# A change to a kernel

A Trainium2 kernel in Tile for eight cores. Each change is traced through the code before it is run; then its result is given, and at the end why.

## The inputs

From the reference program:

~~~python
kernel_name = 'mk_seq_postln_d1_jaxref_r4_035990'
~~~

The reference program's inputs, by name, type and shape, before any split over the cores:

~~~text
L0_attn_x: bfloat16 [16, 512, 256]
L0_attn_Wr: bfloat16 [256, 256]
L0_attn_Wk: bfloat16 [256, 256]
L0_attn_Wv: bfloat16 [256, 256]
L0_attn_Wo: bfloat16 [256, 256]
L0_attn_W1: bfloat16 [1024, 256]
L0_attn_b1: bfloat16 [1024]
L0_attn_W2: bfloat16 [256, 1024]
L0_attn_b2: bfloat16 [256]
L0_attn_ln1_g: bfloat16 [256]
L0_attn_ln1_b: bfloat16 [256]
L0_attn_ln2_g: bfloat16 [256]
L0_attn_ln2_b: bfloat16 [256]
L0_ffn_We: bfloat16 [8, 256, 256]
L0_ffn_be: bfloat16 [8, 256]
L0_ffn_Wg: bfloat16 [256, 8]
L0_ffn_bg: bfloat16 [8]
~~~

## The kernel

This version passes the check below.

~~~python
from concourse import bass, mybir
from concourse.masks import make_identity
F32 = mybir.dt.float32
BF16 = mybir.dt.bfloat16
F16 = mybir.dt.float16
U32 = mybir.dt.uint32
I32 = mybir.dt.int32
ALU = mybir.AluOpType
ACTF = mybir.ActivationFunctionType
PSUM = bass.MemoryType.PSUM
T = 512
D = 256
F = 1024
E = 8
RW = 27
HW = 36
OW = 20
SYNC = 2.0**-10
XS = 1.0 / 64
PAD = 64
EPS = 1e-5
DECAY = 0.9
def input_shard_spec():
    return {"L0_attn_x": (("core_a", "core_b", "hbm"), None, None)}
def kernel(tc, ins, outs):
    nc = tc.nc
    out = outs[0]
    x = ins["L0_attn_x"]
    def g(n):
        return ins["L0_attn_" + n]
    from contextlib import ExitStack
    with ExitStack() as es:
        cp = es.enter_context(tc.tile_pool(name="const", bufs=1))
        st = [es.enter_context(tc.tile_pool(name=f"s{s}", bufs=1)) for s in range(2)]
        pp = [es.enter_context(tc.tile_pool(name=f"ps{s}", bufs=4, space=PSUM)) for s in range(2)]
        def ps(s, shape=(128, 512), dt=F32):
            return pp[s].tile(list(shape), dt, tag="ps", name="ps")
        nc.scalar.preload_act_table_set("natural_log_exp_and_others")
        xtok = [st[s].tile([128, 4, D], BF16, name="xtok") for s in range(2)]
        nat = {n: cp.tile([128, 2, D], BF16, name="n" + n) for n in ("Wr", "Wk", "Wv", "Wo")}
        def ld_x(eng, s):
            eng.dma_start(out=xtok[s][:], in_=x[s].rearrange("(b p) d -> p b d", p=128))
        def ld_w(eng, n):
            eng.dma_start(out=nat[n][:], in_=g(n)[:, :].rearrange("(m p) d -> p m d", p=128))
        ld_x(nc.sync, 0)
        ld_w(nc.scalar, "Wr")
        ld_w(nc.gpsimd, "Wk")
        ld_w(nc.sync, "Wv")
        ld_x(nc.scalar, 1)
        ld_w(nc.sync, "Wo")
        xpb = [st[s].tile([128, 4, D], BF16, name="xpb") for s in range(2)]
        nW1 = cp.tile([128, 8, D], BF16, name="nW1")
        nc.sync.dma_start(out=nW1[:], in_=g("W1")[:, :].rearrange("(m p) d -> p m d", p=128))
        nW2 = cp.tile([128, 2, F], BF16, name="nW2")
        nc.sync.dma_start(out=nW2[:], in_=g("W2")[:, :].rearrange("(m p) f -> p m f", p=128))
        We = cp.tile([128, 2, E, D], BF16, name="We")
        for k in range(2):
            nc.sync.dma_start(out=We[:, k], in_=ins["L0_ffn_We"][:, k * 128 : (k + 1) * 128, :].rearrange("e p o -> p e o"))
        Wg = cp.tile([128, 2, E], BF16, name="Wg")
        nc.sync.dma_start(out=Wg[:], in_=ins["L0_ffn_Wg"][:, :].rearrange("(k p) e -> p k e", p=128))
        be = cp.tile([8, D], BF16, name="be")
        nc.sync.dma_start(out=be[:], in_=ins["L0_ffn_be"][:, :])
        bg = cp.tile([1, E], BF16, name="bg")
        nc.sync.dma_start(out=bg[:], in_=ins["L0_ffn_bg"][:].unsqueeze(0))
        def colvec(src, n, name, scale=1.0):
            b = cp.tile([128, n], BF16, name=name + "b")
            nc.sync.dma_start(out=b[:], in_=src[:].rearrange("(k p) -> p k", p=128))
            f = cp.tile([128, n], F32, name=name)
            nc.gpsimd.tensor_scalar(out=f[:], in0=b[:], scalar1=scale, scalar2=0.0, op0=ALU.mult, op1=ALU.add)
            return f
        g1c = colvec(g("ln1_g"), 2, "g1c", XS)
        b1c = colvec(g("ln1_b"), 2, "b1c", XS)
        fb1 = colvec(g("b1"), 8, "fb1")
        fb2 = colvec(g("b2"), 2, "fb2")
        g2r = cp.tile([128, D], BF16, name="g2r")
        nc.sync.dma_start(out=g2r[:], in_=g("ln2_g")[:].partition_broadcast(128))
        b2r = cp.tile([128, D], BF16, name="b2r")
        nc.sync.dma_start(out=b2r[:], in_=g("ln2_b")[:].partition_broadcast(128))
        for s in range(2):
            nc.sync.dma_start(out=xpb[s][:], in_=x[s].rearrange("(p b) d -> p b d", b=4))
        idb = cp.tile([128, 128], BF16, name="idb")
        make_identity(nc, idb[:])
        idf = cp.tile([128, 128], F32, name="idf")
        nc.gpsimd.tensor_copy(out=idf[:], in_=idb[:])
        ones1 = cp.tile([1, 128], BF16, name="ones1")
        nc.gpsimd.memset(ones1[:], 1.0)
        decay = cp.tile([128, T], F32, name="decay")
        nc.gpsimd.memset(decay[:], DECAY)
        EX = cp.tile([128, 128], BF16, name="EX")
        nc.gpsimd.tensor_scalar(out=EX[:], in0=idb[:], scalar1=1.0 / XS, scalar2=0.0, op0=ALU.mult, op1=ALU.add)
        epsc = cp.tile([128, 1], F32, name="epsc")
        nc.gpsimd.memset(epsc[:], EPS)
        oneb = cp.tile([128, 1], BF16, name="oneb")
        nc.gpsimd.memset(oneb[:], 1.0)
        iota = cp.tile([128, E], F32, name="iota")
        for e in range(E):
            nc.gpsimd.memset(iota[:, e : e + 1], float(e))
        sel = cp.tile([8, E, 128], BF16, name="sel")
        nc.gpsimd.tensor_copy(out=sel[:], in_=idb[0:8, 0:8].unsqueeze(2).to_broadcast([8, 8, 128]))
        def views(s):
            v = {}
            def raw(name, nbytes):
                return st[s].tile([128, nbytes // 4], F32, name=name)
            bigA, bigB, c8 = raw("bigA", 18432), raw("bigB", 16384), raw("c8", 8192)
            tokA, x3t, xt = raw("tokA", 4096), raw("x3t", 4608), raw("xt", 2048)
            v["X1"] = bigA[:, 0 : 6 * 18 * 32].rearrange("p (m c l) -> p m c l", m=6, l=32)
            v["X2"] = bigA[:].rearrange("p (m c l) -> p m c l", m=8, l=32)
            v["xs"] = bigA[:, 0:4096].bitcast(BF16).rearrange("p (k e t) -> p k e t", k=2, e=E)
            v["W1"] = bigB[:, 0 : 6 * T].rearrange("p (m c l) -> p m c l", m=6, l=32)
            v["W2"] = bigB[:].rearrange("p (m c l) -> p m c l", m=8, l=32)
            v["Gb"] = bigB[:, 0:2048].bitcast(BF16).rearrange("p (e t) -> p e t", e=E)
            v["every"] = [c8[:].bitcast(BF16).rearrange("p (r f) -> p r f", r=8), bigB[:, 2048:4096].bitcast(BF16).rearrange("p (r f) -> p r f", r=8)]
            v["hk"] = c8[:, 0 : 2 * T].rearrange("p (k t) -> p k t", k=2)
            v["s1"] = c8[:].bitcast(BF16).rearrange("p (f t) -> p f t", f=8)
            v["x1n"] = v["t3"] = tokA[:].rearrange("p (b d) -> p b d", b=4)
            v["X3"] = x3t[:].rearrange("p (m c l) -> p m c l", m=2, l=16)
            v["x3"] = x3t[:, 0:1024].rearrange("p (b d) -> p b d", b=4)
            v["xT"] = v["xh"] = xt[:].bitcast(BF16).rearrange("p (k t) -> p k t", k=2)
            v["xl"] = st[s].tile([128, 2, T], BF16, name="xl")[:]
            v["mine"] = st[s].tile([128, 4, D], BF16, name="mine")[:]
            v["W3"] = st[s].tile([128, 2, T // 16, 16], F32, name="W3")[:]
            v["y"] = st[s].tile([128, 2, T], F16, name="y")[:]
            v["sk"] = st[s].tile([128, T], BF16, name="sk")[:]
            v["x1h"] = st[s].tile([128, 2, T], F16, name="x1h")[:]
            v["s2"] = st[s].tile([128, 2, T], BF16, name="s2")[:]
            v["xb"] = st[s].tile([128, 4, D], F32, name="xb")[:]
            small = {}
            def sm(name, shape, dt=F32):
                if name not in small:
                    small[name] = st[s].tile(list(shape), dt, name=name)
                return small[name]
            v["sm"] = sm
            return v
        V = [views(s) for s in range(2)]
        dms = cp.tile([128, 6], F32, name="dms")
        WT = {}
        def evac(i, out, in_):
            if i % 2 == 0:
                nc.vector.tensor_copy(out=out, in_=in_)
            else:
                nc.scalar.copy(out=out, in_=in_)
        def tr_x(s):
            p = ps(s, (128, 2, T), BF16)
            for k in range(2):
                for b in range(4):
                    nc.tensor.transpose(p[:, k, b * 128 : (b + 1) * 128], xtok[s][:, b, k * 128 : (k + 1) * 128], idb[:])
            for k in range(2):
                evac(k, V[s]["xT"][:, k], p[:, k])
        def tr_w(n, s, i, dt=BF16):
            t = cp.tile([128, 2, D], dt, name="T" + n)
            p = ps(s, (128, 2, D), BF16)
            for k in range(2):
                for m in range(2):
                    nc.tensor.transpose(p[:, k, m * 128 : (m + 1) * 128], nat[n][:, m, k * 128 : (k + 1) * 128], idb[:])
            evac(i, t[:], p[:])
            WT[n] = t
        def lif(s, ph, X, Wt, m, L, W, serial, post):
            C = T // L
            sm = V[s]["sm"]
            v, wt, v0 = (sm(n + ph, [128, m, C]) for n in ("v", "wt", "v0"))
            def drive(q):
                return X[:, :, q // L : q // L + C, q % L]
            def reset(out, w):
                nc.vector.scalar_tensor_tensor(out=out, in0=w, scalar=2.0, in1=w, op0=ALU.is_lt, op1=ALU.mult)
            def charge(out, v, x):
                nc.vector.scalar_tensor_tensor(out=out, in0=v, scalar=0.5, in1=x, op0=ALU.mult, op1=ALU.add)
            if serial:
                for t in range(T):
                    w = Wt[:, :, t // L, t % L]
                    xt = X[:, :, (PAD + t) // L, t % L]
                    if t == 0:
                        nc.vector.tensor_copy(out=w, in_=xt)
                    else:
                        reset(v[:, :, 0], Wt[:, :, (t - 1) // L, (t - 1) % L])
                        charge(w, v[:, :, 0], xt)
                post()
                return
            for j in range(1, W + L):
                wp = drive(PAD - W) if j == 1 else (wt[:] if j <= W else Wt[:, :, :, j - 1 - W])
                vv = v0 if j == W else v
                reset(vv[:], wp)
                charge(wt[:] if j < W else Wt[:, :, :, j - W], vv[:], drive(PAD - W + j))
            post()
            ve = sm("ve" + ph, [128, m, C + 1])
            nc.gpsimd.memset(ve[:, :, 0:1], 0.0)
            reset(ve[:, :, 1:], Wt[:, :, :, L - 1])
            nc.vector.tensor_tensor(out=v[:], in0=v0[:], in1=ve[:, :, 0:C], op=ALU.subtract)
            d = s * 3 + int(ph) - 1
            nc.vector.tensor_reduce(out=dms[:, d : d + 1], in_=v[:], op=ALU.max, axis=mybir.AxisListType.XY, apply_absolute_value=True)
        def rstd_of(s, mv, tag, want_nm=True):
            n = mv.shape[1]
            sm = V[s]["sm"]
            r = sm("r" + tag, [128, n])
            ln = sm("ln" + tag, [128, n])
            nc.scalar.activation(out=ln[:], in_=mv[:, :, 1], func=ACTF.Ln, bias=epsc[:], scale=1.0)
            nc.scalar.activation(out=r[:], in_=ln[:], func=ACTF.Exp, scale=-0.5)
            if not want_nm:
                return r, None
            nm = sm("nm" + tag, [128, n])
            nc.vector.scalar_tensor_tensor(out=nm[:], in0=mv[:, :, 0], scalar=-1.0, in1=r[:], op0=ALU.mult, op1=ALU.mult)
            return r, nm
        def stats(s, zs, tag):
            bs = V[s]["sm"]("bs" + tag, [128, 4, 6])
            mv = V[s]["sm"]("mv" + tag, [128, 4, 2])
            for b in range(4):
                nc.vector.bn_stats(out=bs[:, b], in_=zs[b])
                nc.vector.bn_aggr(out=mv[:, b], in_=bs[:, b])
            return mv
        def normalize(b, out, z, mv, r, nm):
            if b % 2:
                nc.scalar.activation(out=out, in_=z, func=ACTF.Identity, scale=r[:, b : b + 1], bias=nm[:, b : b + 1])
            else:
                nc.vector.tensor_scalar(out=out, in0=z, scalar1=mv[:, b, 0:1], scalar2=r[:, b : b + 1], op0=ALU.subtract, op1=ALU.mult)
        def zbanks(s):
            banks = [ps(s), ps(s)]
            return banks, [banks[b // 2][:, (b % 2) * D : (b % 2 + 1) * D] for b in range(4)]
        def add_T(zs, t, ident, first, last, step=1):
            for b in range(4):
                for k in range(2):
                    nc.tensor.matmul(
                        zs[b][:, k * 128 : (k + 1) * 128], lhsT=t[:, k, b * 128 : (b + 1) * 128] if step == 1 else t[:, k, b::4], rhs=ident[:],
                        start=(first and b % 2 == 0 and k == 0), stop=(last and b % 2 == 1 and k == 1), skip_group_check=True,
                    )
        def drive_evac(i, X, f, L, p, scale, bias):
            o = X[:, f, PAD // L :, :]
            pi = p[:].rearrange("p (c l) -> p c l", l=L)
            if i % 2:
                nc.scalar.activation(out=o, in_=pi, func=ACTF.Identity, bias=bias, scale=scale)
            else:
                nc.vector.tensor_scalar(out=o, in0=pi, scalar1=scale, scalar2=bias, op0=ALU.mult, op1=ALU.add)
        def drive1(s):
            X = V[s]["X1"]
            nc.gpsimd.memset(X[:, :, 0 : PAD // 32, :], 0.0)
            for i, n in enumerate(("Wr", "Wk", "Wv")):
                for m in range(2):
                    p = ps(s)
                    for k in range(2):
                        nc.tensor.matmul(p[:], lhsT=WT[n][:, k, m * 128 : (m + 1) * 128], rhs=V[s]["xT"][:, k, :], start=(k == 0), stop=(k == 1))
                    evac(m, X[:, i * 2 + m, 2:, :], p[:].rearrange("p (c l) -> p c l", l=32))
        def body(s, serial):
            v = V[s]
            y, x1h = v["y"], v["x1h"]
            def post1():
                fl = lambda m: v["W1"][:, m].rearrange("p c l -> p (c l)")
                kv, h = v["hk"][:, 0], v["hk"][:, 1]
                for k in range(2):
                    nc.vector.tensor_scalar(out=v["sk"], in0=fl(2 + k), scalar1=2.0, scalar2=None, op0=ALU.is_ge)
                    nc.vector.scalar_tensor_tensor(out=kv, in0=fl(4 + k), scalar=2.0, in1=v["sk"], op0=ALU.is_ge, op1=ALU.mult)
                    nc.vector.tensor_tensor_scan(out=h, data0=decay[:], data1=kv, initial=0.0, op0=ALU.mult, op1=ALU.add)
                    nc.vector.scalar_tensor_tensor(out=y[:, k], in0=fl(k), scalar=2.0, in1=h, op0=ALU.is_ge, op1=ALU.mult)
            lif(s, "1", v["X1"], v["W1"], 6, 32, RW, serial, post1)
            yield
            banks, zs = zbanks(s)
            add_T(zs, v["xT"], idb, True, False)
            for b in range(4):
                for k in range(2):
                    nc.tensor.matmul(zs[b], lhsT=y[:, k, b * 128 : (b + 1) * 128], rhs=WT["Wo"][:, k, :], start=False, stop=(k == 1 and b % 2 == 1), skip_group_check=True)
            mv = stats(s, zs, "1")
            r, nm = rstd_of(s, mv, "1")
            x1n = v["x1n"]
            for b in range(4):
                normalize(b, x1n[:, b], zs[b], mv, r, nm)
            for k in range(2):
                p = ps(s)
                for b in range(4):
                    nc.tensor.transpose(p[:, b * 128 : (b + 1) * 128], x1n[:, b, k * 128 : (k + 1) * 128], idf[:])
                if k:
                    nc.scalar.activation(out=x1h[:, k], in_=p[:], func=ACTF.Identity, scale=g1c[:, k : k + 1], bias=b1c[:, k : k + 1])
                else:
                    nc.vector.tensor_scalar(out=x1h[:, k], in0=p[:], scalar1=g1c[:, k : k + 1], scalar2=b1c[:, k : k + 1], op0=ALU.mult, op1=ALU.add)
            X = v["X2"]
            nc.gpsimd.memset(X[:, :, 0 : PAD // 32, :], 0.0)
            for f in range(8):
                p = ps(s)
                for k in range(2):
                    nc.tensor.matmul(p[:], lhsT=W1T[:, k, f * 128 : (f + 1) * 128], rhs=x1h[:, k, :], start=(k == 0), stop=(k == 1))
                drive_evac(f, X, f, 32, p, 1.0 / XS, fb1[:, f : f + 1])
            def post2():
                for f in range(8):
                    nc.vector.tensor_scalar(out=v["s1"][:, f], in0=v["W2"][:, f].rearrange("p c l -> p (c l)"), scalar1=2.0, scalar2=None, op0=ALU.is_ge)
            lif(s, "2", X, v["W2"], 8, 32, HW, serial, post2)
            yield
            X = v["X3"]
            nc.gpsimd.memset(X[:, :, 0 : PAD // 16, :], 0.0)
            for m in range(2):
                p = ps(s)
                for f in range(8):
                    nc.tensor.matmul(p[:], lhsT=W2T[:, f, m * 128 : (m + 1) * 128], rhs=v["s1"][:, f, :], start=(f == 0), stop=(f == 7))
                drive_evac(m, X, m, 16, p, 1.0, fb2[:, m : m + 1])
            def post3():
                for m in range(2):
                    nc.vector.tensor_scalar(out=v["s2"][:, m], in0=v["W3"][:, m].rearrange("p c l -> p (c l)"), scalar1=2.0, scalar2=None, op0=ALU.is_ge)
            lif(s, "3", X, v["W3"], 2, 16, OW, serial, post3)
        def lockstep(gens):
            gens = list(gens)
            while gens:
                gens = [t for t in gens if next(t, "end") != "end"]
        tr_x(0)
        tr_w("Wr", 0, 0)
        tr_w("Wk", 1, 1)
        tr_w("Wv", 0, 0)
        drive1(0)
        tr_x(1)
        drive1(1)
        tr_w("Wo", 0, 1)
        W1T = cp.tile([128, 2, F], BF16, name="W1T")
        for k in range(2):
            p = ps(1, (128, F), BF16)
            for m in range(8):
                nc.tensor.transpose(p[:, m * 128 : (m + 1) * 128], nW1[:, m, k * 128 : (k + 1) * 128], idb[:])
            nc.scalar.copy(out=W1T[:, k, :], in_=p[:])
        W2T = cp.tile([128, 8, D], BF16, name="W2T")
        for h in range(2):
            p = ps(1, (128, 4, D), BF16)
            for f in range(4):
                for m in range(2):
                    ff = h * 4 + f
                    nc.tensor.transpose(p[:, f, m * 128 : (m + 1) * 128], nW2[:, m, ff * 128 : (ff + 1) * 128], idb[:])
            nc.scalar.copy(out=W2T[:, h * 4 : (h + 1) * 4, :], in_=p[:])
        for s in range(2):
            for b in range(4):
                nc.gpsimd.tensor_tensor(out=V[s]["xb"][:, b], in0=xpb[s][:, b], in1=b2r[:], op=ALU.add)
        def tail(s):
            sm = V[s]["sm"]
            t3, x3, xh, xl = (V[s][n] for n in ("t3", "x3", "xh", "xl"))
            banks, zs = zbanks(s)
            add_T(zs, V[s]["x1h"], EX, True, False, 4)
            add_T(zs, V[s]["s2"], idb, False, True, 4)
            mv = stats(s, zs, "2")
            r, nm = rstd_of(s, mv, "2", False)
            yield
            for b in range(4):
                nc.vector.scalar_tensor_tensor(out=t3[:, b], in0=zs[b], scalar=mv[:, b, 0:1], in1=g2r[:], op0=ALU.subtract, op1=ALU.mult)
            for b in range(4):
                nc.vector.scalar_tensor_tensor(out=t3[:, b], in0=t3[:, b], scalar=r[:, b : b + 1], in1=V[s]["xb"][:, b], op0=ALU.mult, op1=ALU.add)
            mv = stats(s, [t3[:, b] for b in range(4)], "3")
            r, nm = rstd_of(s, mv, "3")
            yield
            for b in range(4):
                normalize(b, x3[:, b], t3[:, b], mv, r, nm)
            yield
            for k in range(2):
                p = ps(s)
                for b in range(4):
                    nc.tensor.transpose(p[:, b * 128 : (b + 1) * 128], x3[:, b, k * 128 : (k + 1) * 128], idf[:])
                nc.scalar.copy(out=xh[:, k], in_=p[:])
                nc.vector.tensor_tensor(out=xl[:, k], in0=p[:], in1=xh[:, k], op=ALU.subtract)
            yield
            lp = ps(s, (128, 4, E))
            for b in range(4):
                tok = slice(b * 128, (b + 1) * 128)
                for i, xx in enumerate((xh, xl)):
                    for k in range(2):
                        nc.tensor.matmul(lp[:, b], lhsT=xx[:, k, tok], rhs=Wg[:, k, :], start=(i == 0 and k == 0), stop=False)
                nc.tensor.matmul(lp[:, b], lhsT=ones1[:], rhs=bg[:], start=False, stop=True)
            lg = sm("lg", [128, 4, E])
            nc.vector.tensor_copy(out=lg[:], in_=lp[:])
            mx, ix = sm("mx", [128, 4, 8]), sm("ix", [128, 4, 8], U32)
            for b in range(4):
                nc.vector.max(out=mx[:, b], in_=lg[:, b])
            dd, ee = sm("dd", [128, 4]), sm("ee", [128, 4])
            nc.vector.tensor_tensor(out=dd[:], in0=mx[:, :, 1], in1=mx[:, :, 0], op=ALU.subtract)
            nc.scalar.activation(out=ee[:], in_=dd[:], func=ACTF.Exp)
            for b in range(4):
                nc.vector.max_index(out=ix[:, b], in_max=mx[:, b], in_values=lg[:, b])
            yield
            ixf = sm("ixf", [128, 4, 2])
            nc.vector.tensor_copy(out=ixf[:], in_=ix[:, :, 0:2])
            G = sm("G", [128, 2, 4, E])
            for i in range(2):
                nc.vector.tensor_tensor(out=G[:, i], in0=iota[:].unsqueeze(1).to_broadcast([128, 4, E]), in1=ixf[:, :, i : i + 1].to_broadcast([128, 4, E]), op=ALU.is_equal)
            gt, den = sm("gt", [128, 4, 2]), sm("den", [128, 4])
            nc.vector.tensor_scalar(out=den[:], in0=ee[:], scalar1=1.0, scalar2=None, op0=ALU.add)
            nc.vector.reciprocal(out=gt[:, :, 0], in_=den[:])
            nc.vector.tensor_tensor(out=gt[:, :, 1], in0=gt[:, :, 0], in1=ee[:], op=ALU.mult)
            for i in range(2):
                nc.vector.tensor_tensor(out=G[:, i], in0=G[:, i], in1=gt[:, :, i : i + 1].to_broadcast([128, 4, E]), op=ALU.mult)
            nc.vector.tensor_tensor(out=G[:, 0], in0=G[:, 0], in1=G[:, 1], op=ALU.add)
            p = ps(s, (8, 512))
            for b in range(4):
                nc.tensor.transpose(p[:, b * 128 : (b + 1) * 128], G[:, 0, b, :], idf[:])
            GT = sm("GT", [8, T], BF16)
            nc.scalar.copy(out=GT[:], in_=p[:])
            yield
            Gb, xs = V[s]["Gb"], V[s]["xs"]
            for e in range(E):
                p = ps(s)
                nc.tensor.matmul(p[:], lhsT=sel[:, e, :], rhs=GT[:], start=True, stop=True)
                nc.scalar.copy(out=Gb[:, e, :], in_=p[:])
                for k in range(2):
                    eng = nc.gpsimd if (k == 1 and e % 3 == 2) else nc.vector
                    eng.tensor_tensor(out=xs[:, k, e, :], in0=xh[:, k, :], in1=Gb[:, e, :], op=ALU.mult)
            yield
            if "z4" not in V[s]:
                V[s]["z4"] = zbanks(s)
            zs = V[s]["z4"][1]
            add_T(zs, xh, idb, True, False)
            add_T(zs, xl, idb, False, False)
            for b in range(4):
                tok = slice(b * 128, (b + 1) * 128)
                nc.tensor.matmul(zs[b], lhsT=GT[:, tok], rhs=be[:], start=False, stop=False, skip_group_check=True)
                for e in range(E):
                    for k in range(2):
                        nc.tensor.matmul(zs[b], lhsT=xs[:, k, e, tok], rhs=We[:, k, e, :], start=False, stop=(e == 7 and k == 1 and b % 2 == 1), skip_group_check=True)
        def norm4(s, h):
            sm = V[s]["sm"]
            zs, mine = V[s]["z4"][1], V[s]["mine"]
            bs, mv = sm(f"bs4{h}", [128, 2, 6]), sm(f"mv4{h}", [128, 2, 2])
            for i in range(2):
                nc.vector.bn_stats(out=bs[:, i], in_=zs[2 * h + i])
                nc.vector.bn_aggr(out=mv[:, i], in_=bs[:, i])
            r, nm = rstd_of(s, mv, f"4{h}")
            for i in range(2):
                normalize(i, mine[:, 2 * h + i], zs[2 * h + i], mv, r, nm)
        o = out[:, :, :].rearrange("(r s) (p b) d -> s p r (b d)", s=2, p=128)
        def gather(s, h):
            ev = V[s]["every"][h]
            with tc.collective(replica_groups=[list(range(8))], shared_outs=[ev], sems=1) as cc:
                (recv,) = cc.sems
                cc.remote_dma_broadcast_einops(ev, V[s]["mine"][:, 2 * h : 2 * h + 2].rearrange("p b d -> p (b d)"), remote_sem=recv, repeat="R p f -> S p R f")
                cc.wait_inc(recv, 16, acquire=[ev])
            for q in range(2):
                nc.sync.dma_start(out=o[s][:, 4 * q : 4 * q + 4, h * 2 * D : (h + 1) * 2 * D], in_=ev[:, 4 * q : 4 * q + 4, :])
        def whole(s, serial):
            yield from body(s, serial)
            yield
            yield from tail(s)
            if s == 0:
                yield
                for h in range(2):
                    norm4(s, h)
        lockstep(whole(s, False) for s in range(2))
        bad = cp.tile([128, 6], BF16, name="bad")
        nc.vector.tensor_scalar(out=bad[:], in0=dms[:], scalar1=SYNC, scalar2=None, op0=ALU.is_gt)
        p = ps(0, (1, 6))
        nc.tensor.matmul(p[0:1, :], lhsT=oneb[:], rhs=bad[:], start=True, stop=True)
        flag = cp.tile([1, 1], I32, name="flag")
        nc.vector.tensor_reduce(out=flag[:], in_=p[0:1, :], op=ALU.max, axis=mybir.AxisListType.X)
        flag = nc.values_load(flag[0:1, 0:1], engines=[mybir.EngineType.PE, mybir.EngineType.DVE, mybir.EngineType.Activation, mybir.EngineType.Pool])
        with tc.If(flag != 0):
            for s in range(2):
                tr_x(s)
                drive1(s)
            lockstep(whole(s, True) for s in range(2))
        for h in range(2):
            gather(0, h)
        for h in range(2):
            norm4(1, h)
            gather(1, h)
~~~

## The check

Each version is built for the chip and then run in the instruction-level simulator with its race detector on. The run must end, and the outputs must be finite and agree with the reference within bounds. A version can fail by a data race, a semaphore race, a deadlock, NaN or inf, wrong values, a read of memory that it has not written, or a refusal by the build. The simulator fills memory that was never written with NaN and refuses most reads of bytes that still belong to an earlier tile. Tile gives a tile its slot at its first write; tiles of one tag take their slots in the order in which the code first writes them, while other ready work may be reordered; a deadlock over slots is found when the kernel is built.

## Change 1, to the kernel above

~~~diff
--- before.py
+++ after.py
@@ -1,5 +1,6 @@
 from concourse import bass, mybir
 from concourse.masks import make_identity
+from concourse.replica_groups import get_cc_xor_peer_info
 F32 = mybir.dt.float32
 BF16 = mybir.dt.bfloat16
 F16 = mybir.dt.float16
@@ -36,6 +37,7 @@
         def ps(s, shape=(128, 512), dt=F32):
             return pp[s].tile(list(shape), dt, tag="ps", name="ps")
         nc.scalar.preload_act_table_set("natural_log_exp_and_others")
+        pid = nc.sync.partition_id()
         xtok = [st[s].tile([128, 4, D], BF16, name="xtok") for s in range(2)]
         nat = {n: cp.tile([128, 2, D], BF16, name="n" + n) for n in ("Wr", "Wk", "Wv", "Wo")}
         def ld_x(eng, s):
@@ -412,15 +414,6 @@
             r, nm = rstd_of(s, mv, f"4{h}")
             for i in range(2):
                 normalize(i, mine[:, 2 * h + i], zs[2 * h + i], mv, r, nm)
-        o = out[:, :, :].rearrange("(r s) (p b) d -> s p r (b d)", s=2, p=128)
-        def gather(s, h):
-            ev = V[s]["every"][h]
-            with tc.collective(replica_groups=[list(range(8))], shared_outs=[ev], sems=1) as cc:
-                (recv,) = cc.sems
-                cc.remote_dma_broadcast_einops(ev, V[s]["mine"][:, 2 * h : 2 * h + 2].rearrange("p b d -> p (b d)"), remote_sem=recv, repeat="R p f -> S p R f")
-                cc.wait_inc(recv, 16, acquire=[ev])
-            for q in range(2):
-                nc.sync.dma_start(out=o[s][:, 4 * q : 4 * q + 4, h * 2 * D : (h + 1) * 2 * D], in_=ev[:, 4 * q : 4 * q + 4, :])
         def whole(s, serial):
             yield from body(s, serial)
             yield
@@ -429,7 +422,10 @@
                 yield
                 for h in range(2):
                     norm4(s, h)
-        lockstep(whole(s, False) for s in range(2))
+        run = [whole(s, False) for s in range(2)]
+        for _ in range(3):
+            for t in run:
+                next(t)
         bad = cp.tile([128, 6], BF16, name="bad")
         nc.vector.tensor_scalar(out=bad[:], in0=dms[:], scalar1=SYNC, scalar2=None, op0=ALU.is_gt)
         p = ps(0, (1, 6))
@@ -437,13 +433,33 @@
         flag = cp.tile([1, 1], I32, name="flag")
         nc.vector.tensor_reduce(out=flag[:], in_=p[0:1, :], op=ALU.max, axis=mybir.AxisListType.X)
         flag = nc.values_load(flag[0:1, 0:1], engines=[mybir.EngineType.PE, mybir.EngineType.DVE, mybir.EngineType.Activation, mybir.EngineType.Pool])
+        lockstep(run)
         with tc.If(flag != 0):
             for s in range(2):
                 tr_x(s)
                 drive1(s)
             lockstep(whole(s, True) for s in range(2))
-        for h in range(2):
-            gather(0, h)
+        pieces = [(s, h) for s in range(2) for h in range(2)]
         for h in range(2):
             norm4(1, h)
-            gather(1, h)
+        def part(s, h):
+            return V[s]["mine"][:, 2 * h : 2 * h + 2].rearrange("p b d -> p (b d)")
+        ev = [V[s]["every"][h] for s, h in pieces]
+        with tc.collective(replica_groups=[list(range(8))], shared_outs=ev, sems=4) as cc:
+            for arm in tc.SwitchCoreId([mybir.EngineType.Pool], n=128):
+                me = arm.logical % 8
+                if me:
+                    root = get_cc_xor_peer_info(arm.logical, me)
+                    for i, (s, h) in enumerate(pieces):
+                        cc.remote_dma(ev[i][:, me, :], part(s, h), remote_sem=cc.sems[i], pid=root.peer_pid, routing_id=root.peer_routing_id, dma_engine_mask=root.peer_dma_mask)
+                else:
+                    cc.wait_entry_barrier(synchronizes=ev)
+                    for i in range(4):
+                        n = sum(get_cc_xor_peer_info(arm.logical ^ c, c).peer_dma_mask.bit_count() for c in range(1, 8))
+                        cc.wait_inc(cc.sems[i], n, acquire=[ev[i]])
+        o = out[:, :, :].rearrange("(r s) (p b) d -> s p r (b d)", s=2, p=128)
+        with tc.If(pid == 0):
+            for i, (s, h) in enumerate(pieces):
+                cols = slice(h * 2 * D, (h + 1) * 2 * D)
+                nc.sync.dma_start(out=o[s][:, 0, cols], in_=part(s, h))
+                nc.sync.dma_start(out=o[s][:, 1:8, cols], in_=ev[i][:, 1:8, :])
~~~

### Trace

1. The hunks, in order.
 - Import of `get_cc_xor_peer_info`.
 - `pid = nc.sync.partition_id()`: one SP value held to the end.
 - `o` and `gather` removed: four broadcast collectives, each with one semaphore and `wait_inc(recv, 16, ...)`, and eight output DMAs.
 - `lockstep(whole(s, False) ...)` becomes three `next(t)` rounds over `run`; `lockstep(run)` moves after the flag. Touches `dms`, `bad`, `flag` and one `ps0` slot.
 - The tail becomes both `norm4(1, h)` calls, then one collective over four `ev` views with four semaphores, `SwitchCoreId` on Pool, `remote_dma` into `ev[i][:, me, :]`, root waits, and output DMAs under `tc.If(pid == 0)`.

2. Do three rounds finish the bodies? `body` yields after `lif(s, "1", ...)`, then after `lif(s, "2", ...)`. The third `next` runs `X3`, `lif(s, "3", ...)`, falls out of `yield from body`, and stops at the bare `yield` in `whole`. No trip reaches `tail`, and none raises StopIteration.

3. Are all six columns of `dms` written before `bad` reads them? `d = s * 3 + int(ph) - 1` gives 0, 1, 2 for s=0 and 3, 4, 5 for s=1. Each is written by the `tensor_reduce` at the end of a non-serial `lif`. All six come in the three rounds, so the `bad` read meets no NaN fill. The tail writes nothing to `dms`, so the flag has its former value.

4. PSUM slots. `p = ps(0, (1, 6))` now takes its slot after the last body drive tile and before tail's `zbanks(0)`. Its readers are only the reduce into `flag`, so it is released without need of a later tile. Previously it came while `z4` held two of the four slots; now `z4` does not exist yet. Inside the tail the first `zbanks` takes two slots, `p` tiles take the others, and `z4` is allocated last, as before. In the If branch `"z4" not in V[s]` is false, so both `z4` banks are reused and two slots remain for `zbanks`, which the serial body fills and frees in turn. The build sees no new slot cycle.

5. Can the early `values_load` block an engine for ever? PE does the `bad` matmul, DVE the reduce, and the loads follow `flag`. Nothing before `flag` needs a tail instruction. The chain is acyclic: DVE, PE, DVE, loads. The register is then used by `tc.If(flag != 0)` on the same four engines. That block holds Pool, PE, ACT and DVE work only, with no `nc.sync` line, so SP not being in the list does not matter.

6. `lockstep(run)`: each generator resumes after its third yield, enters `tail`, and s=0 goes on to `norm4(0, h)`. `mine` of s=0 is written there, and again in the If if the flag is set. The new collective reads it after both. `mine` of s=1 is written by the two `norm4(1, h)` calls after the If, reading `z4` of s=1, which is live. So all four `part(s, h)` are written before any send.

7. Shapes. `part(s, h)` is `[128, 2 * 256]` = `[128, 512]` BF16. `every[0]` is c8: 8192 bytes = 4096 BF16 = 8 × 512. `every[1]` is `bigB[:, 2048:4096]`, also 8 × 512. `ev[i][:, me, :]` is `[128, 512]`. The slices agree, and partitions come from dim 0 only.

8. Could a send overwrite live data on the root? c8 holds `s1`, read by the W2 matmuls; the upper half of bigB holds part of `W2`. A fast core 3 might send while core 0 is still in its body. `shared_outs=ev` names all four views, so root readiness depends on its local accessors of those tiles. `Gb` is `bigB[:, 0:2048]`, disjoint from `every[1]`. The send arm writes no explicit entry wait, whereas the root arm has `cc.wait_entry_barrier(synchronizes=ev)`. Does `remote_dma` itself wait for the entry? The removed `gather` also sent with no explicit barrier line, through a different call. The body of `remote_dma` is left out; the printed lines fit a send that waits by itself and a root that sends nothing and so must wait explicitly. This remains the residual doubt.

9. Peers. For logical 5: `me` = 5 and the peer is 5 ^ 5 = 0. For logical 7 it is 0; for logical 13, me=5, 13 ^ 5 = 8, base of its group. Every sender addresses its own group's root. Rows 1..7 of `ev` are written by distinct senders, so writes do not overlap.

10. Semaphore counts. The root waits `n = sum(... bit_count() for c in range(1, 8))`, evaluating `get_cc_xor_peer_info(arm.logical ^ c, c)`: for c=5 that is sender 5 towards root 0, the same arguments as sender 5's own call. So the mask counted is the mask used. If a mask has 2 bits, n = 14; with 16 bits, n = 112. Does each send increment by its engine count? The Trainium skill, on why a DMA increments its semaphore by 16, says each participating engine posts a +1 after its data; for a masked remote send it does not give the total. The removed wait of 16 for eight incoming pieces is consistent with 2 per piece. Waiting for the full sum over all seven senders means no intermediate value is relied on.

11. Semaphore race? `cc.sems[i]` belongs to piece i alone, so four waits cannot be filled by another piece's increments. That respects the DMA page's warning about sharing a semaphore between transfers whose partial completions can fill an earlier wait: here the only wait is on the total.

12. Output. `o[s][:, 0, cols]` takes core 0's own `part(s, h)`; `o[s][:, 1:8, cols]` takes `ev[i][:, 1:8, :]`. Row 0 of `ev` is never sent and never read, so no unwritten byte is read. `cols` is 0:512 or 512:1024 of 1024, and `(r s)` puts core r's stream s at 2r+s, unchanged. `acquire=[ev[i]]` on Pool makes the SP reads depend on the wait. DMA reads of SBUF bf16 from SP are plain copies, legal there. The pid value lives on SP, where all instructions of that If run.

13. Do the other cores need `out`? They now leave it unwritten; previously every core wrote the full copy. Which core's copy is compared is left out. The gather to core 0 with `pid == 0` is a coherent design only if core 0's copy counts; no printed line denies it.

14. Weighing. Flag order, slots, shapes, peers and counts close. The riskiest new access is the remote write into core 0's `c8` and `bigB`, closed by `shared_outs=ev` together with the entry barrier, with the send's implicit wait unseen. The second doubt is outputs of cores 1 to 7. Neither gives a certain fault, so a pass is forecast, with a race or NaN next.

Verdict before the run: it passes the check (chance of passing: 71 in 100).

### Result

The version passed the check.

## Why change 1 passed

A near version produced NaN or inf:

~~~text
concourse.bass_interp.WorkerFailure: Worker process crashed during simulation: 2 (exit code 1), 3 (exit code 1), 4 (exit code 1), 5 (exit code 1), 6 (exit code 1), 7 (exit code 1), 8 (exit code 1)
Worker 2 raised bass_rust.NonfiniteError: bigB_188 has 890 nan elements, 0.19400460379464285%
(The other workers' errors are in this exception's `raised`, and on stderr.)
~~~

From that version to this one:

~~~diff
--- before.py
+++ after.py
@@ -38,4 +38,5 @@
             return pp[s].tile(list(shape), dt, tag="ps", name="ps")
         nc.scalar.preload_act_table_set("natural_log_exp_and_others")
+        pid = nc.sync.partition_id()
         xtok = [st[s].tile([128, 4, D], BF16, name="xtok") for s in range(2)]
         nat = {n: cp.tile([128, 2, D], BF16, name="n" + n) for n in ("Wr", "Wk", "Wv", "Wo")}
@@ -458,6 +459,7 @@
                         cc.wait_inc(cc.sems[i], n, acquire=[ev[i]])
         o = out[:, :, :].rearrange("(r s) (p b) d -> s p r (b d)", s=2, p=128)
-        for i, (s, h) in enumerate(pieces):
-            cols = slice(h * 2 * D, (h + 1) * 2 * D)
-            nc.sync.dma_start(out=o[s][:, 0, cols], in_=part(s, h))
-            nc.sync.dma_start(out=o[s][:, 1:8, cols], in_=ev[i][:, 1:8, :])
+        with tc.If(pid == 0):
+            for i, (s, h) in enumerate(pieces):
+                cols = slice(h * 2 * D, (h + 1) * 2 * D)
+                nc.sync.dma_start(out=o[s][:, 0, cols], in_=part(s, h))
+                nc.sync.dma_start(out=o[s][:, 1:8, cols], in_=ev[i][:, 1:8, :])
~~~

The easiest place to break is the output copy. Only the arm with `me == 0` receives: it alone has `cc.wait_inc(cc.sems[i], n, acquire=[ev[i]])`, and every other core only sends. On cores 1 to 7 nobody writes rows 1 to 7 of the gathered layout into `ev`, so those bytes hold whatever `bigB` and `c8` held before.

The line that keeps this right is `with tc.If(pid == 0):`, fed by `pid = nc.sync.partition_id()`. The output DMAs run on SP, so SP holds the value it branches on.

The near version lacks exactly these lines and reads `ev[i][:, 1:8, :]` on every core. Workers 2 to 8 crashed and worker 1 is not listed, which fits seven non-root cores and one root. The message names `bigB_188` with NaN elements. The message does not name the DMA, but its numbers fit this read: 890 is 0.194 percent of 458,752 = 128 × 7 × 512, the size of `ev[i][:, 1:8, :]`. On those cores the upper half of `bigB` was last written as `W2` floats, and the view `bigB[:, 2048:4096].bitcast(BF16)` reads them as BF16: the low halves of floats can form NaN patterns.

On the root, the four waits cover the seven senders' pieces before SP reads, and row 0 comes from `part(s, h)`. The settled rule that later accesses to `acquire=` buffers wait comes from the tools; the non-finite refusal comes from the message.

On a chip. No chip run of this version is shown, and a pass in the simulator leaves that open.

The trace in hindsight. The forecast was right. Step 12 decided it, though it named only row 0 as the unread part; it did not say that rows 1 to 7 are garbage on cores 1 to 7, which is what the near run shows. Step 13 treated the `If` as a question of which copy is compared; it is also what stops the stale read.

Step 2 holds: the body has two yields, and the bare one in `whole` is the third. 

Steps 8 and 10 rested on left-out lines: whether a send waits for entry, and the increment per engine. The pass settles both in the simulator only. It also settles that cores 1 to 7 need not write `out`.

To carry over. When a broadcast to all cores becomes a gather to one root, check that every read of the receive buffer is confined to the core that receives into it, because the other cores still hold earlier data there.
